# A change to a kernel

A Trainium2 kernel in Tile for eight cores. Each change is traced through the code before it is run; then its result is given, and at the end why.

## The inputs

From the reference program:

~~~python
kernel_name = 'mk_audio_tower_d1_tok_audfeat768_r4_4eade9'
~~~

The reference program's inputs, by name, type and shape, before any split over the cores:

~~~text
x: bfloat16 [128, 125, 192]
L0_tok_gamma: bfloat16 [192]
L0_tok_beta: bfloat16 [192]
L0_tok_w: bfloat16 [192]
L0_tok_b: bfloat16 [1]
L0_attn_w_qkv: bfloat16 [192, 2304]
L0_attn_w_out: bfloat16 [768, 192]
L0_attn_b_out: bfloat16 [192]
L0_ffn_shared_gate: bfloat16 [192, 384]
L0_ffn_shared_up: bfloat16 [192, 384]
L0_ffn_shared_down: bfloat16 [384, 192]
L0_ffn_routed_gate: bfloat16 [3, 192, 384]
L0_ffn_routed_up: bfloat16 [3, 192, 384]
L0_ffn_routed_down: bfloat16 [3, 384, 192]
L0_ffn_router_w: bfloat16 [192, 3]
L0_ffn_routing_bias: bfloat16 [3]
~~~

## The kernel

This version passes the check below. Lines that stand in the diff are not repeated here, as marked.

~~~python
import numpy as np
import ml_dtypes
from contextlib import ExitStack
import concourse.bass as bass
import concourse.tile as tile
from concourse import mybir
BF = mybir.dt.bfloat16
F32 = mybir.dt.float32
ACT = mybir.ActivationFunctionType
ALU = mybir.AluOpType
AX = mybir.AxisListType
ET = mybir.EngineType
NB, NT, KP, D = 16, 125, 87, 192
H, DH, E, I = 12, 64, 3, 384
HP = H // 2
INNER = H * DH
GB = 4
NG = NB // GB
GT = GB * KP
# ... lines 20 to 30 stand in the diff
    nc = tc.nc
    out = outs[0]
    x = ins["x"]
    ident_np = np.eye(128, dtype=np.float32).astype(ml_dtypes.bfloat16)
    iota_np = np.broadcast_to(np.arange(KP, dtype=np.float32), (128, KP)).astype(ml_dtypes.bfloat16)
    cb_np = np.concatenate([ident_np, iota_np], axis=1)
    tri_np = np.where(np.arange(NT)[None, :] < np.arange(128)[:, None], -1e-30, 0.0).astype(np.float32)
    cb_d = nc.inline_tensor(np.ascontiguousarray(cb_np), name="cbf")
    tri_d = nc.inline_tensor(tri_np, name="ctri")
# ... lines 40 to 53 stand in the diff
        x_sb = cp.tile([128, NB, D], BF, name="x_sb")
        gb = cp.tile([128, 3, D], BF, name="gb")
        b0 = cp.tile([128, 1], BF, name="b0")
        xv = x[:, :, :].rearrange("b n d -> n b d")
        def load_x(g):
            dma(out=x_sb[:NT, g * GB:(g + 1) * GB, :], in_=xv[:, g * GB:(g + 1) * GB, :])
        load_x(0)
        dma(out=gb[:, 0, :], in_=ins["L0_tok_gamma"][:].partition_broadcast(128))
        dma(out=gb[:, 1, :], in_=ins["L0_tok_w"][:].partition_broadcast(128))
        dma(out=cb[:, :], in_=cb_d[:, :])
        dma(out=tri[:, :], in_=tri_d[:, :])
        dma(out=gb[:, 2, :], in_=ins["L0_tok_beta"][:].partition_broadcast(128))
        dma(out=b0[:, :], in_=ins["L0_tok_b"][:].partition_broadcast(128))
        wqkv = cp.tile([128, 2, 3 * INNER], BF, name="wqkv")
        dma(out=wqkv[:, 0, :], in_=ins["L0_attn_w_qkv"][0:128, :])
        dma(out=wqkv[64:128, 1, :], in_=ins["L0_attn_w_qkv"][128:192, :])
        load_x(1)
        load_x(2)
        load_x(3)
# ... lines 73 to 80 stand in the diff
        dma(out=rw[0:64, 1, :], in_=rwd[128:192, :])
        dma(out=rw[64:128, 1, :], in_=rwd[0:64, :])
        dma(out=rw[:, 2, :], in_=rwd[64:192, :])
        rb = cp.tile([128, E], BF, name="rb")
        dma(out=rb[:, :], in_=ins["L0_ffn_routing_bias"][:].partition_broadcast(128))
        wgu = cp.tile([128, 2, 2, 4, I], BF, name="wgu")
        for j, nm in enumerate(("gate", "up")):
            s = ins["L0_ffn_shared_" + nm]
            r = ins["L0_ffn_routed_" + nm]
            dma(out=wgu[:, 0, j, 0, :], in_=s[0:128, :])
            dma(out=wgu[0:64, 1, j, 0, :], in_=s[128:192, :])
            dma(out=wgu[:, 0, j, 1:4, :], in_=r[:, 0:128, :].rearrange("e k i -> k e i"))
            dma(out=wgu[0:64, 1, j, 1:4, :], in_=r[:, 128:192, :].rearrange("e k i -> k e i"))
        wd = cp.tile([128, 4, 3, D], BF, name="wd")
# ... lines 95 to 112 stand in the diff
        bsum = cp.tile([128, 1], F32, name="bsum")
        csum = cp.tile([128, 1], F32, name="csum")
        STT(out=gw[:], in0=gb[:, 0, :], scalar=1.0, in1=gb[:, 1, :], op0=ALU.mult, op1=ALU.mult, accum_out=gsum[:])
        xn = cp.tile([128, NB, D], BF, name="xn")
# ... lines 117 to 144 stand in the diff
            if g == 0:
# ... lines 146 to 169 stand in the diff
            s3 = G[g]["s3"]
# ... lines 171 to 322 stand in the diff
            nc.vector.reciprocal(out=r[:n, 0], in_=r[:n, 1])
            nc.vector.tensor_reduce(out=m[:n, 0], in_=r[:n, 0], axis=AX.X, op=ALU.min)
            TT(out=r[:n, 1], in0=r[:n, 0], in1=m[:n, 0].to_broadcast([n, NCH, E]), op=ALU.not_equal)
            TT(out=m[:n, 1], in0=r[:n, 1, :, 1:2], in1=r[:n, 1, :, 2:3], op=ALU.mult)
            kp = r[:n, 2]
            TS(out=kp[:, :, 0:1], in0=m[:n, 1], scalar1=-1.0, scalar2=1.0, op0=ALU.mult, op1=ALU.add)
            STT(out=kp[:, :, 1:2], in0=m[:n, 1], scalar=1.0, in1=r[:n, 1, :, 2:3], op0=ALU.add, op1=ALU.subtract)
            nc.vector.tensor_copy(out=kp[:, :, 2:3], in_=r[:n, 1, :, 2:3])
            TT(out=r[:n, 1], in0=kp, in1=r[:n, 0], op=ALU.mult)
            nc.vector.tensor_reduce(out=m[:n, 0], in_=r[:n, 1], axis=AX.X, op=ALU.add)
            nc.vector.reciprocal(out=m[:n, 1], in_=m[:n, 0])
            G[g]["cw"] = cw = wk.tile([128, NCH, E], F32, name="cw")
            TT(out=cw[:n], in0=r[:n, 1], in1=m[:n, 1].to_broadcast([n, NCH, E]), op=ALU.mult)
        def gu_units(g):
# ... lines 337 to 377 stand in the diff
            for i, f in enumerate(a):
                f()
                while j < nb and (j + 1) * na <= (i + 1) * nb:
                    b[j]()
# ... lines 382 to 387 stand in the diff
        sel_a(1)
        q0 = qkv_units(0)
        for f in q0[:8]:
            f()
        sel_b(1)
# ... lines 393 to 421 stand in the diff
~~~

## The check

Each version is built for the chip and then run in the instruction-level simulator with its race detector on. The run must end, and the outputs must be finite and agree with the reference within bounds. A version can fail by a data race, a semaphore race, a deadlock, NaN or inf, wrong values, a read of memory that it has not written, or a refusal by the build. The simulator fills memory that was never written with NaN and refuses most reads of bytes that still belong to an earlier tile. Tile gives a tile its slot at its first write; tiles of one tag take their slots in the order in which the code first writes them, while other ready work may be reordered; a deadlock over slots is found when the kernel is built.

## Change 1, to the kernel above

~~~diff
--- before.py
+++ after.py
@@ -20,11 +20,8 @@
 CH = 116
 NCH = GT // CH
 EPS = 1e-5
-NBLK = HP * GB
-UB = 5
-NU = (NBLK + UB - 1) // UB
-TAB_A = "natural_log_exp_and_others"
-TAB_B = "silu_and_others"
+BIG = 1e26
+TAB = "exp_and_others"
 def input_shard_spec():
     return {"x": (("core_a", "core_b", "hbm"), None, None)}
 def kernel(tc, ins, outs):
@@ -40,14 +37,14 @@
     with ExitStack() as es:
         cp = es.enter_context(tc.sbuf_pool(name="const", bufs=1))
         wk = es.enter_context(tc.sbuf_pool(name="work", bufs=2))
-        pp = es.enter_context(tc.psum_pool(name="ps", bufs=4))
+        pp = es.enter_context(tc.psum_pool(name="ps", bufs=8))
         es.enter_context(tc.manual_schedule(engines={ET.PE, ET.Activation}))
         TT = nc.vector.tensor_tensor
         STT = nc.vector.scalar_tensor_tensor
         TS = nc.vector.tensor_scalar
         MM = nc.tensor.matmul
         def ps(dtype=F32):
-            return pp.tile([128, 2, 512 if dtype == F32 else 1024], dtype, name="ps2", tag="ps2")
+            return pp.tile([128, 512 if dtype == F32 else 1024], dtype, name="bank", tag="bank")
         dma = nc.sync.dma_start
         cb = cp.tile([128, 128 + KP], BF, name="cb")
         tri = cp.tile([128, NT], F32, name="tri")
@@ -73,8 +70,8 @@
         ident = cb[:, 0:128]
         iota = cb[:, 128:128 + KP]
         dma(out=x_sb[NT:NT + 1, :, :], in_=ins["L0_attn_b_out"][:].partition_broadcast(NB).unsqueeze(0))
-        wout = cp.tile([128, HP, D], BF, name="wout")
-        dma(out=wout[:, :, :], in_=ins["L0_attn_w_out"][:, :].rearrange("(a p) d -> p a d", p=128))
+        wo = cp.tile([128, HP, D], BF, name="wo")
+        dma(out=wo[:, :, :], in_=ins["L0_attn_w_out"][:, :].rearrange("(a p) d -> p a d", p=128))
         rw = cp.tile([128, 3, E], BF, name="rw")
         rwd = ins["L0_ffn_router_w"]
         dma(out=rw[:, 0, :], in_=rwd[0:128, :])
@@ -95,18 +92,26 @@
         dma(out=wd[:, 0, :, :], in_=ins["L0_ffn_shared_down"][:, :].rearrange("(a p) d -> p a d", p=128))
         dma(out=wd[:, 1:4, :, :].rearrange("p e a d -> p (e a) d"),
             in_=ins["L0_ffn_routed_down"][:, :, :].rearrange("e (a p) d -> p (e a) d", p=128))
-        ones = cp.tile([128, 64], BF, name="ones")
-        epst = cp.tile([128, 1], F32, name="epst")
+        ones = cp.tile([128, 1], BF, name="ones")
         P = cp.tile([128, NB, 2 * CH + KP], BF, name="P")
+        V1 = [cp.tile([128, GB, H, DH + 1], BF, name=f"V{i}") for i in range(2)]
+        zz = cp.tile([128, NB, 2, H], F32, name="zz")
+        fl = cp.tile([128, 1], F32, name="fl")
+        mhalf = cp.tile([128, GB], F32, name="mhalf")
+        nc.gpsimd.memset(mhalf[:, :], -0.5)
         nc.gpsimd.memset(P[96:128, 0:GB, CH:CH + KP], 1.0)
         nc.gpsimd.memset(wqkv[0:64, 1, :].bitcast(F32), 0.0)
+        nc.gpsimd.memset(V1[0][:, :, :, DH:], 1.0)
+        nc.gpsimd.memset(V1[1][:, :, :, DH:], 1.0)
         nc.gpsimd.memset(ones[:, :], 1.0)
-        nc.gpsimd.memset(epst[:, :], EPS)
+        nc.gpsimd.memset(fl[:, :], 0.0)
         nc.gpsimd.memset(P[96:128, GB:, CH:CH + KP], 1.0)
         nc.gpsimd.memset(P[:, :, 0:CH], 0.0)
         nc.gpsimd.memset(P[:, :, CH + KP:], 0.0)
         nc.gpsimd.memset(wgu[64:128, 1, :, :, :].bitcast(F32), 0.0)
-        nc.scalar.preload_act_table_set(TAB_A)
+        nc.gpsimd.tensor_scalar(out=wd[:].rearrange("p e a d -> p (e a d)"), in0=wd[:].rearrange("p e a d -> p (e a d)"),
+                                scalar1=0.5, scalar2=None, op0=ALU.mult)
+        nc.scalar.preload_act_table_set(TAB)
         gw = cp.tile([128, D], F32, name="gw")
         junk = cp.tile([128, D], F32, name="junk")
         gsum = cp.tile([128, 1], F32, name="gsum")
@@ -117,28 +122,23 @@
         rank = cp.tile([128, NB], F32, name="rank")
         sc = cp.tile([128, NB], F32, name="sc")
         rstd = cp.tile([128, NB], F32, name="rstd")
-        nmr = cp.tile([128, NB], F32, name="nmr")
+        mv = cp.tile([128, NB, 2], F32, name="mv")
         G = [dict() for _ in range(NG)]
-        def moments(t, st, n):
-            me, mo, ce, co = st[:n, :, 1], st[:n, :, 4], st[:n, :, 2], st[:n, :, 5]
-            TT(out=t[:n, 0], in0=me, in1=mo, op=ALU.add)
-            TT(out=t[:n, 1], in0=me, in1=mo, op=ALU.subtract)
-            TT(out=t[:n, 2], in0=ce, in1=co, op=ALU.add)
-            TT(out=t[:n, 1], in0=t[:n, 1], in1=t[:n, 1], op=ALU.mult)
-            STT(out=t[:n, 3], in0=t[:n, 1], scalar=D / 4.0, in1=t[:n, 2], op0=ALU.mult, op1=ALU.add)
+        def rsqrt(o, var, tmp):
+            nc.gpsimd.tensor_scalar(out=tmp, in0=var, scalar1=EPS, scalar2=None, op0=ALU.add)
+            nc.gpsimd.tensor_tensor(out=o, in0=tmp, in1=mhalf[:o.shape[0], 0:o.shape[1]], op=ALU.pow)
         def sel_a(g):
             bs = range(g * GB, (g + 1) * GB)
             gs = slice(g * GB, (g + 1) * GB)
             n = NT
             dot = wk.tile([128, GB], F32, name="dot")
             st = wk.tile([128, GB, 6], F32, name="st")
+            t = wk.tile([128, 6, GB], F32, name="tsm")
             for i, b in enumerate(bs):
                 nc.vector.bn_stats(out=st[:n, i, :], in_=x_sb[:n, b, :])
-            t = wk.tile([128, 10, GB], F32, name="tsm")
-            moments(t, st, n)
-            TS(out=t[:n, 4], in0=t[:n, 3], scalar1=1.0 / D, scalar2=EPS, op0=ALU.mult, op1=ALU.add)
-            nc.scalar.activation(out=t[:n, 5], in_=t[:n, 4], func=ACT.Ln)
-            nc.scalar.activation(out=t[:n, 6], in_=t[:n, 5], func=ACT.Exp, scale=-0.5)
+                nc.vector.bn_aggr(out=mv[:n, b, :], in_=st[:n, i, :])
+            mean, var = mv[:n, gs, 0], mv[:n, gs, 1]
+            rsqrt(t[:n, 0], var, t[:n, 5])
             for i, b in enumerate(bs):
                 STT(out=junk[:n], in0=x_sb[:n, b, :], scalar=1.0, in1=gw[:n], op0=ALU.mult, op1=ALU.mult,
                     accum_out=dot[:n, i:i + 1])
@@ -146,24 +146,23 @@
                 STT(out=junk[:], in0=gb[:, 2, :], scalar=1.0, in1=gb[:, 1, :], op0=ALU.mult, op1=ALU.mult,
                     accum_out=bsum[:])
                 TT(out=csum[:], in0=bsum[:], in1=b0[:], op=ALU.add)
-            TT(out=t[:n, 7], in0=t[:n, 6], in1=t[:n, 6], op=ALU.mult)
-            TT(out=t[:n, 7], in0=t[:n, 7], in1=t[:n, 4], op=ALU.mult)
-            TS(out=t[:n, 7], in0=t[:n, 7], scalar1=-0.5, scalar2=1.5, op0=ALU.mult, op1=ALU.add)
-            TT(out=rstd[:n, gs], in0=t[:n, 6], in1=t[:n, 7], op=ALU.mult)
-            STT(out=nmr[:n, gs], in0=t[:n, 0], scalar=-0.5, in1=rstd[:n, gs], op0=ALU.mult, op1=ALU.mult)
-            TT(out=t[:n, 8], in0=dot[:n, :], in1=rstd[:n, gs], op=ALU.mult)
-            STT(out=t[:n, 9], in0=nmr[:n, gs], scalar=gsum[:n, 0:1], in1=t[:n, 8], op0=ALU.mult, op1=ALU.add)
-            TS(out=sc[:n, gs], in0=t[:n, 9], scalar1=csum[:n, 0:1], scalar2=None, op0=ALU.add)
+                TS(out=gsum[:], in0=gsum[:], scalar1=-1.0, scalar2=None, op0=ALU.mult)
+            STT(out=t[:n, 3], in0=mean, scalar=gsum[:n, 0:1], in1=dot[:n, :], op0=ALU.mult, op1=ALU.add)
+            TT(out=t[:n, 1], in0=t[:n, 0], in1=t[:n, 0], op=ALU.mult)
+            STT(out=t[:n, 2], in0=var, scalar=EPS, in1=t[:n, 1], op0=ALU.add, op1=ALU.mult)
+            TS(out=t[:n, 2], in0=t[:n, 2], scalar1=-0.5, scalar2=1.5, op0=ALU.mult, op1=ALU.add)
+            TT(out=rstd[:n, gs], in0=t[:n, 0], in1=t[:n, 2], op=ALU.mult)
+            TT(out=t[:n, 4], in0=t[:n, 3], in1=rstd[:n, gs], op=ALU.mult)
+            TS(out=sc[:n, gs], in0=t[:n, 4], scalar1=csum[:n, 0:1], scalar2=None, op0=ALU.add)
             s3 = wk.tile([128, 3, GB], BF, name="s3")
             nc.vector.tensor_copy(out=s3[:n, 0], in_=sc[:n, gs])
-            TT(out=t[:n, 0], in0=sc[:n, gs], in1=s3[:n, 0], op=ALU.subtract)
-            nc.vector.tensor_copy(out=s3[:n, 1], in_=t[:n, 0])
-            TT(out=s3[:n, 2], in0=t[:n, 0], in1=s3[:n, 1], op=ALU.subtract)
+            TT(out=t[:n, 5], in0=sc[:n, gs], in1=s3[:n, 0], op=ALU.subtract)
+            nc.vector.tensor_copy(out=s3[:n, 1], in_=t[:n, 5])
+            TT(out=s3[:n, 2], in0=t[:n, 5], in1=s3[:n, 1], op=ALU.subtract)
             G[g]["s3"] = s3
-            if g > 0:
-                for i, b in enumerate(bs):
-                    nc.gpsimd.tensor_scalar(out=xn[:n, b, :], in0=x_sb[:n, b, :], scalar1=rstd[:n, b:b + 1],
-                                            scalar2=nmr[:n, b:b + 1], op0=ALU.mult, op1=ALU.add)
+            for i, b in enumerate(bs):
+                nc.gpsimd.tensor_scalar(out=xn[:n, b, :], in0=x_sb[:n, b, :], scalar1=mv[:n, b, 0:1],
+                                        scalar2=rstd[:n, b:b + 1], op0=ALU.subtract, op1=ALU.mult)
         def sel_b(g):
             bs = range(g * GB, (g + 1) * GB)
             n = NT
@@ -171,152 +170,159 @@
             srow = ps()
             for i, b in enumerate(bs):
                 for k in range(3):
-                    MM(srow[:n, 0, i * n:(i + 1) * n], lhsT=s3[:n, k, i:i + 1].to_broadcast([n, n]),
+                    MM(srow[:n, i * n:(i + 1) * n], lhsT=s3[:n, k, i:i + 1].to_broadcast([n, n]),
                        rhs=ident[:n, :n], start=(k == 0), stop=(k == 2))
-            if g == 0:
-                for i, b in enumerate(bs):
-                    nc.scalar.activation(out=xn[:n, b, :], in_=x_sb[:n, b, :], func=ACT.Identity,
-                                         scale=rstd[:n, b:b + 1], bias=nmr[:n, b:b + 1])
             jk = wk.tile([128, NT], BF, name="jk")
             for i, b in enumerate(bs):
-                STT(out=jk[:n], in0=srow[:n, 0, i * n:(i + 1) * n], scalar=sc[:n, b:b + 1], in1=tri[:n],
+                STT(out=jk[:n], in0=srow[:n, i * n:(i + 1) * n], scalar=sc[:n, b:b + 1], in1=tri[:n],
                     op0=ALU.subtract, op1=ALU.is_gt, accum_out=rank[:n, b:b + 1])
                 TS(out=P[:n, b, CH:CH + KP], in0=iota[:n], scalar1=rank[:n, b:b + 1], scalar2=None, op0=ALU.is_equal)
         def sel_c(g):
             n = NT
-            gx = ps()
-            for i in range(GB):
-                b = g * GB + i
-                sl = slice(i * KP, (i + 1) * KP)
-                MM(gx[:, 0, sl], lhsT=xn[:n, b, 0:128], rhs=P[:n, b, CH:CH + KP], start=True, stop=True)
-                MM(gx[:, 1, sl], lhsT=xn[:n, b, 64:192], rhs=P[:n, b, CH:CH + KP], start=True, stop=True)
             G[g]["xnT"] = xnT = wk.tile([128, 2, GT], BF, name="xnT")
-            nc.scalar.copy(out=xnT[:], in_=gx[:, :, 0:GT])
+            for k in range(2):
+                gx = ps()
+                for i in range(GB):
+                    b = g * GB + i
+                    MM(gx[:, i * KP:(i + 1) * KP], lhsT=xn[:n, b, k * 64:k * 64 + 128], rhs=P[:n, b, CH:CH + KP],
+                       start=True, stop=True)
+                if k == 0:
+                    nc.scalar.copy(out=xnT[:, k, :], in_=gx[:, 0:GT])
+                else:
+                    nc.vector.tensor_copy(out=xnT[:, k, :], in_=gx[:, 0:GT])
         def alloc_qkv(g):
             G[g]["qT"] = wk.tile([128, HP, GT], BF, name="qT")
             G[g]["kT"] = wk.tile([128, HP, GT], BF, name="kT")
-            G[g]["V"] = wk.tile([128, GB, INNER], BF, name="V")
             G[g]["oT"] = wk.tile([128, HP, GT], BF, name="oT")
         def qk_unit(g, p):
             xnT = G[g]["xnT"]
-            t = ps()
             for j in range(2):
+                t = ps()
                 e0 = j * INNER + p * 128
                 for k in range(2):
-                    MM(t[:, j, 0:GT], lhsT=wqkv[:, k, e0:e0 + 128], rhs=xnT[:, k, :], start=(k == 0), stop=(k == 1))
-            nc.scalar.copy(out=G[g]["qT"][:, p, :], in_=t[:, 0, 0:GT])
-            nc.vector.tensor_copy(out=G[g]["kT"][:, p, :], in_=t[:, 1, 0:GT])
+                    MM(t[:, 0:GT], lhsT=wqkv[:, k, e0:e0 + 128], rhs=xnT[:, k, :], start=(k == 0), stop=(k == 1))
+                if j == 0:
+                    nc.scalar.copy(out=G[g]["qT"][:, p, :], in_=t[:, 0:GT])
+                else:
+                    nc.vector.tensor_copy(out=G[g]["kT"][:, p, :], in_=t[:, 0:GT])
         def v_unit(g, b):
             xnT = G[g]["xnT"]
             bs = slice(b * KP, (b + 1) * KP)
-            t = ps()
             for j in range(2):
+                t = ps()
                 e0 = 2 * INNER + j * 384
                 for k in range(2):
-                    MM(t[:KP, j, 0:384], lhsT=xnT[:, k, bs], rhs=wqkv[:, k, e0:e0 + 384], start=(k == 0), stop=(k == 1))
-            nc.scalar.copy(out=G[g]["V"][:KP, b, :].rearrange("p (a e) -> p a e", a=2), in_=t[:KP, :, 0:384])
+                    MM(t[:KP, 0:384], lhsT=xnT[:, k, bs], rhs=wqkv[:, k, e0:e0 + 384], start=(k == 0), stop=(k == 1))
+                nc.scalar.copy(out=V1[g % 2][:KP, b, j * 6:(j + 1) * 6, 0:DH],
+                               in_=t[:KP, 0:384].rearrange("p (h d) -> p h d", h=6))
         def qkv_units(g):
             alloc_qkv(g)
             return [lambda p=p: qk_unit(g, p) for p in range(HP)] + [lambda b=b: v_unit(g, b) for b in range(GB)]
-        def at_r(g, u):
+        def at_r(g, u, mx=False):
             qT, kT = G[g]["qT"], G[g]["kT"]
-            blks = range(u * UB, min((u + 1) * UB, NBLK))
-            nb = len(blks)
-            T = ps()
-            for i, blk in enumerate(blks):
-                p, b = divmod(blk, GB)
-                bs = slice(b * KP, (b + 1) * KP)
+            b, hf = divmod(u, 2)
+            bs = slice(b * KP, (b + 1) * KP)
+            w = 3 * KP
+            def scores(T, a, bb, start):
+                for j in range(3):
+                    for par in range(2):
+                        r = slice(par * 64, par * 64 + 64)
+                        MM(T[par][:KP, j * KP:(j + 1) * KP], lhsT=a[r, hf * 3 + j, bs], rhs=bb[r, hf * 3 + j, bs],
+                           start=start, stop=True, skip_group_check=not start)
+            if mx:
+                S = [ps(), ps()]
+                scores(S, qT, kT, True)
+                nm = wk.tile([128, 2, 3], BF, name="nm", bufs=1)
                 for par in range(2):
-                    r = slice(par * 64, par * 64 + 64)
-                    MM(T[:KP, par, i * KP:(i + 1) * KP], lhsT=kT[r, p, bs], rhs=qT[r, p, bs], start=True, stop=True)
-            at = wk.tile([128, 2, UB * KP], BF, name="at", bufs=3)
-            nc.scalar.activation(out=at[:KP, :, 0:nb * KP], in_=T[:KP, :, 0:nb * KP], func=ACT.Exp, scale=DH ** -0.5)
+                    nc.vector.tensor_reduce(out=nm[:KP, par], in_=S[par][:KP, 0:w].rearrange("p (j m) -> p j m", j=3),
+                                            axis=AX.X, op=ALU.max, negate=True)
+            T = [ps(), ps()]
+            if mx:
+                for par in range(2):
+                    for j in range(3):
+                        MM(T[par][:KP, j * KP:(j + 1) * KP], lhsT=nm[:KP, par, j:j + 1].to_broadcast([KP, KP]),
+                           rhs=ident[:KP, :KP], start=(j == 0), stop=False, skip_group_check=True)
+            scores(T, kT, qT, not mx)
+            at = wk.tile([128, 2, w], BF, name="at", bufs=4)
+            for par in range(2):
+                nc.scalar.activation(out=at[:KP, par, :], in_=T[par][:KP, 0:w], func=ACT.Exp, scale=DH ** -0.5)
             G[g]["at", u] = at
         def at_c(g, u):
-            V, oT, at = G[g]["V"], G[g]["oT"], G[g]["at", u]
-            blks = range(u * UB, min((u + 1) * UB, NBLK))
-            w = len(blks) * KP
+            at = G[g]["at", u]
+            b, hf = divmod(u, 2)
             O = ps()
-            for i, blk in enumerate(blks):
-                p, b = divmod(blk, GB)
+            for j in range(3):
                 for par in range(2):
-                    h = 2 * p + par
-                    MM(O[par * 64:par * 64 + 64, 0, i * KP:(i + 1) * KP], lhsT=V[:KP, b, h * 64:(h + 1) * 64],
-                       rhs=at[:KP, par, i * KP:(i + 1) * KP], start=True, stop=True)
-            for par in range(2):
-                MM(O[par * 64:par * 64 + 64, 1, 0:w], lhsT=ones[:KP, :], rhs=at[:KP, par, 0:w], start=True, stop=True)
-            lz = wk.tile([128, UB * KP], F32, name="lz")
-            rz = wk.tile([128, UB * KP], F32, name="rz")
-            nc.scalar.activation(out=lz[:, 0:w], in_=O[:, 1, 0:w], func=ACT.Ln)
-            nc.scalar.activation(out=rz[:, 0:w], in_=lz[:, 0:w], func=ACT.Exp, scale=-1.0)
-            o0 = u * UB * KP
-            TT(out=oT[:].rearrange("p a n -> p (a n)")[:, o0:o0 + w], in0=O[:, 0, 0:w], in1=rz[:, 0:w], op=ALU.mult)
-        def attn_units(g):
-            units = [lambda: (at_r(g, 0), at_r(g, 1))]
-            for u in range(NU):
-                def f(u=u):
-                    at_c(g, u)
-                    if u + 2 < NU:
-                        at_r(g, u + 2)
-                units.append(f)
-            return units
-        def wout_units(g):
+                    i = 2 * j + par
+                    MM(O[:KP, i * (DH + 1):(i + 1) * (DH + 1)], lhsT=at[:KP, par, j * KP:(j + 1) * KP],
+                       rhs=V1[g % 2][:KP, b, hf * 6 + i, :], start=True, stop=True)
+            if hf == 0:
+                G[g]["o", b] = wk.tile([128, H, DH], BF, name="o", bufs=3)
+            Ov = O[:KP, 0:6 * (DH + 1)].rearrange("p (h d) -> p h d", h=6)
+            hs = slice(hf * 6, hf * 6 + 6)
+            z = zz[:KP, g * GB + b, :, hs]
+            nc.vector.tensor_copy(out=z[:, 0], in_=Ov[:, :, DH])
+            nc.vector.reciprocal(out=z[:, 1], in_=z[:, 0])
+            TT(out=G[g]["o", b][:KP, hs, :], in0=Ov[:, :, 0:DH], in1=z[:, 1].unsqueeze(2).to_broadcast([KP, 6, DH]), op=ALU.mult)
+        def at_x(g, b):
+            o = G[g]["o", b]
+            tp = ps(BF)
+            for p in range(HP):
+                nc.tensor.transpose(tp[:, p * KP:(p + 1) * KP], in_=o[:KP, 2 * p:2 * p + 2, :].rearrange("p h d -> p (h d)"),
+                                    identity=ident[:KP, :KP])
+            nc.scalar.copy(out=G[g]["oT"][:, :, b * KP:(b + 1) * KP], in_=tp[:, 0:HP * KP].rearrange("p (a n) -> p a n", a=HP))
+        def alloc_ffn(g):
+            G[g]["h"] = wk.tile([128, NCH, D], F32, name="h")
+            G[g]["hn"] = wk.tile([128, NCH, 2 * D], BF, name="hn", bufs=1)
+            G[g]["hnT"] = wk.tile([128, 3, GT], BF, name="hnT")
+            G[g]["lp"] = None
+        def wout(g, c):
+            n = CH
             hp = ps()
-            h = wk.tile([128, NCH, D], F32, name="h")
-            st = wk.tile([128, NCH, 6], F32, name="st2")
-            G[g]["h"], G[g]["st2"] = h, st
-            n = CH
-            def unit(c):
-                hs = hp[:n, c // 2, (c % 2) * D:(c % 2 + 1) * D]
-                t0 = g * GT + c * CH
-                bl = list(range(t0 // KP, (t0 + CH - 1) // KP + 1))
-                for i, b in enumerate(bl):
-                    o = CH + t0 - b * KP
-                    MM(hs, lhsT=P[:NT + 1, b, o:o + CH], rhs=x_sb[:NT + 1, b, :], start=(i == 0), stop=False)
-                for p in range(HP):
-                    MM(hs, lhsT=G[g]["oT"][:, p, c * CH:(c + 1) * CH], rhs=wout[:, p, :], start=False, stop=(p == HP - 1))
-                nc.scalar.copy(out=h[:n, c, :], in_=hs)
-                nc.vector.bn_stats(out=st[:n, c, :], in_=hs)
-            return [lambda c=c: unit(c) for c in range(NCH)]
-        def ln2(g):
+            hs = hp[:n, 0:D]
+            t0 = g * GT + c * CH
+            bl = list(range(t0 // KP, (t0 + CH - 1) // KP + 1))
+            for i, b in enumerate(bl):
+                o = CH + t0 - b * KP
+                MM(hs, lhsT=P[:NT + 1, b, o:o + CH], rhs=x_sb[:NT + 1, b, :], start=(i == 0), stop=False)
+            for p in range(HP):
+                MM(hs, lhsT=G[g]["oT"][:, p, c * CH:(c + 1) * CH], rhs=wo[:, p, :], start=False, stop=(p == HP - 1))
+            st = wk.tile([128, 6], F32, name="st2")
+            nc.vector.bn_stats(out=st[:n, :], in_=hs)
+            nc.scalar.copy(out=G[g]["h"][:n, c, :], in_=hs)
+            G[g]["st2"] = st
+        def ln_a(g, c):
             n = CH
             h, st = G[g]["h"], G[g]["st2"]
-            t = wk.tile([128, 8, NCH], F32, name="tsm2")
-            moments(t, st, n)
-            nc.scalar.activation(out=t[:n, 4], in_=t[:n, 3], func=ACT.Ln, scale=1.0 / D, bias=epst[:n, 0:1])
-            nc.scalar.activation(out=t[:n, 5], in_=t[:n, 4], func=ACT.Exp, scale=-0.5)
-            STT(out=t[:n, 6], in0=t[:n, 0], scalar=-0.5, in1=t[:n, 5], op0=ALU.mult, op1=ALU.mult)
-            hf = wk.tile([128, NCH, D], F32, name="hf", bufs=1)
-            hn = wk.tile([128, NCH, 2 * D], BF, name="hn", bufs=1)
-            G[g]["hn"] = hn
-            for c in range(NCH):
-                TS(out=hf[:n, c, :], in0=h[:n, c, :], scalar1=t[:n, 5, c:c + 1], scalar2=t[:n, 6, c:c + 1],
-                   op0=ALU.mult, op1=ALU.add)
-            nc.scalar.copy(out=hn[:n, :, 0:D], in_=hf[:n])
-            TT(out=hn[:n, :, D:], in0=hf[:n], in1=hn[:n, :, 0:D], op=ALU.subtract)
-        def tr(g):
-            n = CH
-            hn = G[g]["hn"]
+            m2 = wk.tile([128, 4], F32, name="m2")
+            nc.vector.bn_aggr(out=m2[:n, 0:2], in_=st[:n, :])
+            rsqrt(m2[:n, 2:3], m2[:n, 1:2], m2[:n, 3:4])
+            hf = wk.tile([128, D], F32, name="hf")
+            TS(out=hf[:n, :], in0=h[:n, c, :], scalar1=m2[:n, 0:1], scalar2=m2[:n, 2:3], op0=ALU.subtract, op1=ALU.mult)
+            G[g]["hf"] = hf
+        def ln_b(g, c):
+            n = CH
+            hn, hf = G[g]["hn"], G[g]["hf"]
+            nc.scalar.copy(out=hn[:n, c, 0:D], in_=hf[:n])
+            nc.gpsimd.tensor_tensor(out=hn[:n, c, D:], in0=hf[:n], in1=hn[:n, c, 0:D], op=ALU.subtract)
+        def tr(g, c):
+            n = CH
+            hn, hnT = G[g]["hn"], G[g]["hnT"]
             tp = ps(BF)
             for k in range(3):
-                for c in range(NCH):
-                    o = (k % 2) * GT + c * CH
-                    nc.tensor.transpose(tp[:, k // 2, o:o + CH], in_=hn[:n, c, k * 128:(k + 1) * 128],
-                                        identity=ident[:n, :n])
-            G[g]["hnT"] = hnT = wk.tile([128, 3, GT], BF, name="hnT")
-            nc.vector.tensor_copy(out=hnT[:, 0:2, :], in_=tp[:, 0, 0:2 * GT].rearrange("p (a t) -> p a t", a=2))
-            nc.vector.tensor_copy(out=hnT[:, 2, :], in_=tp[:, 1, 0:GT])
+                nc.tensor.transpose(tp[:, k * CH:(k + 1) * CH], in_=hn[:n, c, k * 128:(k + 1) * 128], identity=ident[:n, :n])
+            nc.vector.tensor_copy(out=hnT[:, :, c * CH:(c + 1) * CH], in_=tp[:, 0:3 * CH].rearrange("p (k n) -> p k n", k=3))
         def router(g):
             n = CH
             hnT = G[g]["hnT"]
             lp = ps()
             for c in range(NCH):
                 for k in range(3):
-                    MM(lp[:n, 0, c * E:(c + 1) * E], lhsT=hnT[:, k, c * CH:(c + 1) * CH], rhs=rw[:, k, :],
+                    MM(lp[:n, c * E:(c + 1) * E], lhsT=hnT[:, k, c * CH:(c + 1) * CH], rhs=rw[:, k, :],
                        start=(k == 0), stop=(k == 2))
             r = wk.tile([128, 4, NCH, E], F32, name="r")
             m = wk.tile([128, 2, NCH, 1], F32, name="m")
-            TT(out=r[:n, 0], in0=lp[:n, 0, 0:NCH * E].rearrange("p (c e) -> p c e", c=NCH),
+            TT(out=r[:n, 0], in0=lp[:n, 0:NCH * E].rearrange("p (c e) -> p c e", c=NCH),
                in1=rb[:n].unsqueeze(1).to_broadcast([n, NCH, E]), op=ALU.add)
             nc.scalar.activation(out=r[:n, 1], in_=r[:n, 0], func=ACT.Exp, scale=-1.0)
             TS(out=r[:n, 1], in0=r[:n, 1], scalar1=1.0, scalar2=None, op0=ALU.add)
@@ -337,41 +343,75 @@
             G[g]["hT"] = hT = wk.tile([128, 4, 3, GT], BF, name="hT")
             hnT = G[g]["hnT"]
             def unit(e, it):
-                gu = ps()
+                q = []
                 for j in range(2):
+                    q.append(ps())
                     for k in range(2):
-                        MM(gu[:, j, 0:GT], lhsT=wgu[:, k, j, e, it * 128:(it + 1) * 128], rhs=hnT[:, k, :],
+                        MM(q[j][:, 0:GT], lhsT=wgu[:, k, j, e, it * 128:(it + 1) * 128], rhs=hnT[:, k, :],
                            start=(k == 0), stop=(k == 1))
+                th = wk.tile([128, GT], F32, name="th")
                 sg = wk.tile([128, GT], BF, name="sg")
-                nc.scalar.activation(out=sg[:], in_=gu[:, 0, 0:GT], func=ACT.Silu)
-                TT(out=hT[:, e, it, :], in0=gu[:, 1, 0:GT], in1=sg[:], op=ALU.mult)
+                nc.scalar.activation(out=th[:], in_=q[0][:, 0:GT], func=ACT.Tanh, scale=0.5)
+                STT(out=sg[:], in0=th[:], scalar=1.0, in1=q[0][:, 0:GT], op0=ALU.add, op1=ALU.mult)
+                if (e * 3 + it) % 2:
+                    us = wk.tile([128, GT], BF, name="us")
+                    nc.scalar.copy(out=us[:], in_=q[1][:, 0:GT])
+                    nc.gpsimd.tensor_tensor(out=hT[:, e, it, :], in0=us[:], in1=sg[:], op=ALU.mult)
+                else:
+                    TT(out=hT[:, e, it, :], in0=q[1][:, 0:GT], in1=sg[:], op=ALU.mult)
             return [lambda e=e, it=it: unit(e, it) for e in range(4) for it in range(3)]
-        def dn_units(g):
+        def dn_units(g, last=False):
             hT, h, cw = G[g]["hT"], G[g]["h"], G[g]["cw"]
             n = CH
-            y = wk.tile([128, NCH, D], BF, name="y")
+            y = wk.tile([128, NCH * D + 2], BF, name="y")
+            yv = y[:, 0:NCH * D].rearrange("p (c d) -> p c d", c=NCH)
             def unit(c):
-                dn = ps()
+                dn = [ps(), ps()]
                 for e in range(4):
                     for it in range(3):
-                        MM(dn[:n, e // 2, (e % 2) * D:(e % 2 + 1) * D], lhsT=hT[:, e, it, c * CH:(c + 1) * CH],
+                        MM(dn[e // 2][:n, (e % 2) * D:(e % 2 + 1) * D], lhsT=hT[:, e, it, c * CH:(c + 1) * CH],
                            rhs=wd[:, e, it, :], start=(it == 0), stop=(it == 2))
                 a = wk.tile([128, D], F32, name="a")
-                TT(out=a[:n], in0=dn[:n, 0, 0:D], in1=h[:n, c, :], op=ALU.add)
+                TT(out=a[:n], in0=dn[0][:n, 0:D], in1=h[:n, c, :], op=ALU.add)
                 for e in range(1, 4):
-                    STT(out=(y[:n, c, :] if e == 3 else a[:n]), in0=dn[:n, e // 2, (e % 2) * D:(e % 2 + 1) * D],
+                    STT(out=(yv[:n, c, :] if e == 3 else a[:n]), in0=dn[e // 2][:n, (e % 2) * D:(e % 2 + 1) * D],
                         scalar=cw[:n, c, e - 1:e], in1=a[:n], op0=ALU.mult, op1=ALU.add)
-            return [lambda c=c: unit(c) for c in range(NCH)] + [lambda: send(g, y)]
-        def send(g, y):
-            ev = cp.tile([128, 8, NCH * D], BF, name=f"ev{g}")
-            with tc.collective(replica_groups=[list(range(8))], shared_outs=[ev[:CH]], sems=1) as cc:
+            us = [lambda c=c: unit(c) for c in range(NCH)]
+            if last:
+                return [lambda: flag(y)] + us + [lambda: send(g, y, NCH * D + 2)]
+            return us + [lambda: send(g, y)]
+        def flag(y):
+            am = wk.tile([128, 1], F32, name="am", bufs=1)
+            nc.vector.tensor_reduce(out=am[:KP], in_=zz[:KP].rearrange("p b a h -> p (b a h)"), axis=AX.X, op=ALU.max)
+            TS(out=fl[:KP], in0=am[:KP], scalar1=BIG, scalar2=0.0, op0=ALU.is_lt, op1=ALU.is_equal)
+            nc.vector.tensor_copy(out=y[:CH, NCH * D:], in_=fl[:CH].to_broadcast([CH, 2]))
+        def send(g, y, w=NCH * D):
+            ev = G[g]["ev"]
+            with tc.collective(replica_groups=[list(range(8))], shared_outs=[ev[:CH, :, 0:w]], sems=1) as cc:
                 (recv,) = cc.sems
-                inc = cc.remote_dma_broadcast_einops(ev[:CH], y[:CH].rearrange("p c d -> p (c d)"), remote_sem=recv,
+                inc = cc.remote_dma_broadcast_einops(ev[:CH, :, 0:w], y[:CH, 0:w], remote_sem=recv,
                                                      repeat="R p f -> S p R f")
-                cc.wait_inc(recv, inc, acquire=[ev[:CH]])
+                cc.wait_inc(recv, inc, acquire=[ev[:CH, :, 0:w]])
             ov = out[:, :, :].rearrange("b k d -> (b k) d").rearrange("(r g c p) d -> g r p c d", r=8, g=NG, c=NCH)
             for r in range(8):
-                dma(out=ov[g, r], in_=ev[:CH, r, :].rearrange("p (c d) -> p c d", c=NCH))
+                dma(out=ov[g, r], in_=ev[:CH, r, 0:NCH * D].rearrange("p (c d) -> p c d", c=NCH))
+        def tail_steps(g, mx=False):
+            alloc_ffn(g)
+            R = lambda u: at_r(g, u, mx)
+            C = lambda u: at_c(g, u)
+            X = lambda b: at_x(g, b)
+            W = lambda c: wout(g, c)
+            A = lambda c: ln_a(g, c)
+            B = lambda c: ln_b(g, c)
+            Tr = lambda c: tr(g, c)
+            seq = [
+                (R, 0, R, 1), (C, 0, R, 2), (C, 1, R, 3), (X, 0, C, 2, R, 4), (C, 3, R, 5), (X, 1, C, 4, R, 6),
+                (W, 0, C, 5, R, 7), (X, 2, C, 6, A, 0), (W, 1, C, 7, B, 0), (Tr, 0, A, 1), (X, 3, B, 1),
+                (W, 2, Tr, 1), (A, 2), (B, 2), (), (Tr, 2), (lambda _: router(g), 0)]
+            def run(st):
+                for i in range(0, len(st), 2):
+                    st[i](st[i + 1])
+            return [lambda st=st: run(st) for st in seq]
         def merge(a, b):
             na, nb = len(a), len(b)
             j = 0
@@ -382,6 +422,8 @@
                     j += 1
             for f in b[j:]:
                 f()
+        for g in range(NG):
+            G[g]["ev"] = cp.tile([128, 8, NCH * D + 2], BF, name=f"ev{g}")
         sel_a(0)
         sel_b(0)
         sel_c(0)
@@ -393,29 +435,36 @@
         for f in q0[8:]:
             f()
         sel_c(1)
-        nxt = qkv_units(1)
-        fill = nxt[:5]
-        nxt = nxt[5:]
         for g in range(NG):
-            merge(attn_units(g), fill)
-            for f in wout_units(g):
-                f()
-            ln2(g)
+            fill = []
+            if g > 0:
+                fill += gu_units(g - 1) + dn_units(g - 1)
             if g + 2 < NG:
-                sel_a(g + 2)
-            k = 6 if len(nxt) > 6 else len(nxt)
-            for f in nxt[:k]:
-                f()
-            tr(g)
-            if g + 2 < NG:
-                sel_b(g + 2)
-            router(g)
-            nc.scalar.preload_act_table_set(TAB_B)
-            merge(gu_units(g), nxt[k:])
-            if g + 2 < NG:
-                sel_c(g + 2)
-            nc.scalar.preload_act_table_set(TAB_A)
-            nxt = qkv_units(g + 2) if g + 2 < NG else []
-            fill = dn_units(g)
+                fill = [lambda: sel_a(g + 2)] + fill
+            if g + 1 < NG:
+                qk = qkv_units(g + 1)
+                fill += qk[:4]
+                if g + 2 < NG:
+                    fill += [lambda: sel_b(g + 2)]
+                fill += qk[4:]
+                if g + 2 < NG:
+                    fill += [lambda: sel_c(g + 2)]
+            merge(tail_steps(g), fill)
+        for f in gu_units(NG - 1):
+            f()
+        fill = dn_units(NG - 1, True)
         for f in fill:
             f()
+        bp = ps()
+        MM(bp[:1, 0:8], lhsT=ones[:CH, 0:1], rhs=G[NG - 1]["ev"][:CH, :, NCH * D:NCH * D + 1].rearrange("p r o -> p (r o)"),
+           start=True, stop=True)
+        bad = cp.tile([1, 1], mybir.dt.int32, name="bad")
+        nbf = cp.tile([1, 1], F32, name="nbf")
+        nc.vector.tensor_reduce(out=nbf[:], in_=bp[:1, 0:8], axis=AX.X, op=ALU.add)
+        nc.vector.tensor_copy(out=bad[:], in_=nbf[:])
+        nbad = nc.values_load(bad[:1, :1], min_val=0, max_val=8 * 128)
+        with tc.If(nbad > 0):
+            for g in range(NG):
+                sel_c(g)
+                for f in qkv_units(g) + tail_steps(g, True) + gu_units(g) + dn_units(g):
+                    f()
~~~

### Trace

1. The diff, in order.
 - Constants: NBLK, UB, NU, TAB_A, TAB_B go; BIG and TAB come.
 - PSUM: tag "ps2" (two banks, bufs=4) becomes "bank" (one bank, bufs=8).
 - wout becomes wo. New V1[2], zz, fl, mhalf; memsets of V1, fl, mhalf; wd scaled by 0.5.
 - sel_a: bn_aggr into mv, rsqrt on GpSimd. sel_b and sel_c use single banks.
 - Attention: units of (b, half), scores in T[0]/T[1], softmax sum as column DH of V1, new at_x transposes, optional mx path.
 - wout, ln_a, ln_b, tr work per chunk c. gu uses Tanh; dn uses two banks; new flag, send width and tail_steps.
 - Main loop: fill merged with tail_steps. At the end comes a flag matmul, values_load and a `tc.If` that repeats the pipeline.

2. PSUM count. 8 tiles × 2 KiB = 16 KiB per partition, all eight banks. The largest demand in one unit is at_r with mx: S[0], S[1], T[0], T[1], four banks. The readers of S follow scores directly, and those of T follow at once. Can PE stall on a later reader in its own order? The reader of each tile is issued inside the same unit, so eight slots suffice. The two row halves, `r = slice(par * 64, par * 64 + 64)`, write T[par], hence different banks. The Trainium skill's PSUM page warns of different row tiles in one bank; this layout keeps them apart.

3. New names and first writers.
 - V1: columns 0:64 come from v_unit, j=0 heads 0–5 and j=1 heads 6–11; column 64 comes from the memset.
 - zz: `z = zz[:KP, g * GB + b, :, hs]` covers b index 0..15, hf 0 and 1, both slots. flag reads zz[:KP] after all four tails, so every byte is written.
 - fl: memset on 128 rows, then rows 0–86 rewritten; `fl[:CH]` reads 116 rows.
 - y columns 576:578 are written by flag before send of width 578, and ev[3] column 576 is then received for all 8 r. These close.

4. Chunk order in tail_steps. W(0) covers tokens 0–115, blocks 0 and 1: X(0) is in step 4 and X(1) in step 6, ahead of W(0) in step 7. W(1) covers 116–231, blocks 1 and 2: X(2) precedes it. W(2) covers 232–347, blocks 2 and 3: X(3) precedes it. st2 runs W0, A0, W1, A1, W2, A2, never overwritten before use. hf runs A0, B0, A1, B1, A2, B2. Tag "at" has at most three live against bufs=4; tag "o" has at most two against bufs=3.

5. Late binding. `lambda: sel_a(g + 2)` reads the loop's g, but merge runs inside the same iteration. For g=1 the fill is gu_units(0) + dn_units(0). `G[0]["cw"]` was set by router(0) in the last step of tail(0), before dn_units(0) is called. The last main call, dn_units(3, True), also follows router(3). The main path binds the right cw each time.

6. Arithmetic. th = tanh(x/2); (th+1)·x is twice silu, and wd × 0.5 restores it. gsum is negated once, in g == 0, before its use as −mean·gsum; bsum and csum do not use it. Head index hf*6 + 2j + par equals 2p + par with p = hf*3 + j. These are consistent.

7. at_x: six transposes, 2-byte output, 87 columns each, at `tp[:, p * KP:(p + 1) * KP]`. For p=1 the start is slot 87, two bytes past a word boundary. Does each element land where named? The PSUM page says a 2-byte transpose writes pairs in one 4-byte word, the second taking the other half, so slot 87's partner lands in slot 86. On silicon this gives misplaced values. Whether the simulator models it is not shown, so this is a possible value fault only.

8. The If block is traced, even where never taken, because it too is built. The line is `for f in qkv_units(g) + tail_steps(g, True) + gu_units(g) + dn_units(g):`. Python evaluates all four calls before the first f runs.
 - qkv_units(0) makes new qT, kT, oT.
 - tail_steps(0, True) calls alloc_ffn: new h, hn, hnT.
 - gu_units(0) makes a new hT and takes the new hnT.
 - dn_units(0) runs `hT, h, cw = G[g]["hT"], G[g]["h"], G[g]["cw"]`. Who set cw at this moment? Only router does, by `G[g]["cw"] = cw = wk.tile([128, NCH, E], F32, name="cw")`, and in this pass router is a lambda in tail_steps that has not yet run. The captured cw is the main pass's tile.

9. Consequence for slots. "cw" is in pool wk, bufs=2, with no override. Main-pass writes are cw(0), cw(1), cw(2), cw(3). A tile's release depends on all its accessors. dn_units(0) in the If reads the old cw(0) through `scalar=cw[:n, c, e - 1:e]`, and likewise for g=1, 2, 3. So cw(0) and cw(1) stay held until the If. cw(2)'s first write, in router(2) in the main loop, needs one of the two slots.

10. Can a slot come free earlier? The If depends on nbad, from bp, from ev[3], from send(3), after dn(3), which needs cw(3), which follows cw(2). cw(2) waits for the release of cw(0) or cw(1); that waits for the If; the If waits for cw(3). The cycle closes on every schedule, since tiles of a tag are first written in code order. A branch not taken does not alter what is scheduled.

11. Other places. The flag is summed over all eight cores, so the branch direction is uniform. Inside the If, hT, h, hnT and xnT are rebound before use; cw alone is stale.

12. Weighing. The odd transposes are a value risk that the run would show only later. The stale cw makes a slot cycle certain at scheduling, before simulation. The forecast is a deadlock over the "cw" slots found by the build.

Verdict before the run: it deadlocks (chance of passing: 8 in 100).

### Result

The version deadlocked.

~~~text
concourse.bass_interp.DeadlockException: Deadlock detected!
Tile cw_2127 (needed by I-2128, InstTensorTensor from kernel.py::341) is waiting for a slot of tag 'cw' (without tag= or offset=, a tile's tag is its name) of pool 'work' (bufs=2); all of that tag's slots are held by cw_1515, cw_847.
Tile a_2625 (needed by I-2626, InstTensorTensor from kernel.py::375) is waiting for a slot of tag 'a' (without tag= or offset=, a tile's tag is its name) of pool 'work' (bufs=2); all of that tag's slots are held by a_2582, a_2601.
Tile bank_2838 (needed by I-2840, InstMatmult from kernel.py::372) is waiting for a slot of tag 'bank' (without tag= or offset=, a tile's tag is its name) of pool 'ps' (bufs=8); all of that tag's slots are held by bank_2568, bank_2569, bank_2587, bank_2588, bank_2611, bank_2612, bank_2819, bank_2820.
If the tiles on a line above must be live at the same time, raise bufs= for their tag or give some of them another tag.
Core 0, ins I-2584, InstTensorScalarPtr from kernel.py::377 deadlocked waiting for instruction I-2128, InstTensorTensor from kernel.py::341 to complete in instruction I-2584
Core 0, ins I-2585, InstTensorScalarPtr from kernel.py::377 deadlocked waiting for instruction I-2128, InstTensorTensor from kernel.py::341 to complete in instruction I-2585
Core 0, ins I-2585, InstTensorScalarPtr from kernel.py::377 deadlocked waiting for instruction I-2584, InstTensorScalarPtr from kernel.py::377 to complete in instruction I-2585
Core 0, ins I-2586, InstTensorScalarPtr from kernel.py::377 deadlocked waiting for instruction I-2585, InstTensorScalarPtr from kernel.py::377 to complete in instruction I-2586
Core 0, ins I-2605, InstT
~~~

## Trying a fix

Steps 8 to 10 found it: line 341's cw_2127 lacks a slot because cw_847 and cw_1515, groups 0 and 1, await readers in the If. Lines 375, 372 and 377 stall behind it. Each unit of `dn_units` must look up `cw` when it runs.

~~~diff
--- before.py
+++ after.py
@@ -362,9 +362,10 @@
             return [lambda e=e, it=it: unit(e, it) for e in range(4) for it in range(3)]
         def dn_units(g, last=False):
-            hT, h, cw = G[g]["hT"], G[g]["h"], G[g]["cw"]
+            hT, h = G[g]["hT"], G[g]["h"]
             n = CH
             y = wk.tile([128, NCH * D + 2], BF, name="y")
             yv = y[:, 0:NCH * D].rearrange("p (c d) -> p c d", c=NCH)
             def unit(c):
+                cw = G[g]["cw"]
                 dn = [ps(), ps()]
                 for e in range(4):
~~~

In the If, `router(g)` now rebinds `cw` before a down unit reads it, so no first-pass tile of that tag is held and bufs=2 suffices. No tile or byte is added. The deadlock may have hidden a value fault: the transposes of `at_x` start at odd 2-byte slots for odd p, and the simulator may model the paired write. The If's collectives are a smaller risk. Chance of passing: 66 in 100.

The patched version stopped with an error in the simulator.

~~~text
concourse.bass_interp.WorkerFailure: Worker process crashed during simulation: 1 (exit code 1), 2 (exit code 1), 3 (exit code 1), 4 (exit code 1), 5 (exit code 1), 6 (exit code 1), 7 (exit code 1), 8 (exit code 1)
Worker 1 raised ValueError: Offset 87 is not aligned to 4
(The other workers' errors are in this exception's `raised`, and on stderr.)
~~~

### A second try, on top of the first

The first cause held: the build finishes, so the cycle over `cw` is gone and a fault it hid now shows. The message names no line, only offset 87 and alignment 4. The likely source is `at_x`, whose bf16 transposes start at `p * KP`; for p=1 that is 87 elements, or 174 bytes, two past a word boundary. p=3 and p=5 start at 261 and 435, odd too. The transposes in `tr` start at multiples of 116, and the other PSUM writes at a pitch of 87 are fp32. The PSUM page of the Trainium skill says a 2-byte transpose writes whole 4-byte words, so each must start on one. A pitch of KP + 1 = 88 supplies that; the copy must take only the first 87 of each 88. Step 7 had doubted these starts.

~~~diff
--- before.py
+++ after.py
@@ -269,7 +269,8 @@
             tp = ps(BF)
             for p in range(HP):
-                nc.tensor.transpose(tp[:, p * KP:(p + 1) * KP], in_=o[:KP, 2 * p:2 * p + 2, :].rearrange("p h d -> p (h d)"),
+                nc.tensor.transpose(tp[:, p * (KP + 1):p * (KP + 1) + KP], in_=o[:KP, 2 * p:2 * p + 2, :].rearrange("p h d -> p (h d)"),
                                     identity=ident[:KP, :KP])
-            nc.scalar.copy(out=G[g]["oT"][:, :, b * KP:(b + 1) * KP], in_=tp[:, 0:HP * KP].rearrange("p (a n) -> p a n", a=HP))
+            nc.scalar.copy(out=G[g]["oT"][:, :, b * KP:(b + 1) * KP],
+                           in_=tp[:, 0:HP * (KP + 1)].rearrange("p (a n) -> p a n", a=HP)[:, :, 0:KP])
         def alloc_ffn(g):
             G[g]["h"] = wk.tile([128, NCH, D], F32, name="h")
~~~

Starts become 0, 88, 176, 264, 352 and 440, all multiples of 4 in elements and in bytes. Six strips take 528 of 1024 elements, still one bank. The count of 87 stays odd, so each strip's last word pairs with a zero in the spare slot, which the copy never reads. The risks are a simulator limit on odd counts and a later race or value fault, since no earlier run got past this point. Chance of passing: 70 in 100.

The patched version passed the check.

The passing run confirms both cures, each tested by its own run: the late lookup ended the deadlock, and the pitch of 88 ended the alignment error. It does not show whether the `tc.If` body was executed, and the patched version was not run on a chip. The patch adds no ordering and gives up no part of the change, only one unused slot per strip in `tp`.

## Why change 1 failed

The deciding rule for the deadlock is that a tile's release depends on all its accessors, those in the If included, whichever way the branch goes. What fixes the If's place is the code: `nbad` depends on `send` of group 3. Before the change nothing late read an old tile: `fill = dn_units(g)` was called after `router(g)` in the same iteration, and there was no second pass. In the main loop of the change, `dn_units(g - 1)` is called only after the previous tail has run, so those lines are safe.

The second fault has its own rule. By the PSUM page of the Trainium skill, a 2-byte transpose fills whole 4-byte words, so both elements of a pair land where they are named only if the pair is an aligned word. The simulator refuses the odd start instead of misplacing the values. Before the change the only printed transposes were those of `tr`, with even starts and an even count.

On a chip. The build stops while the instructions are being ordered, so no program exists and nothing reaches a chip.

The trace in hindsight. The forecast was right. Steps 8 to 10 decided it. Step 5 is incomplete where it says "For g=1 the fill is gu_units(0) + dn_units(0)": the fill also holds `sel_a(3)`, the `qkv_units(2)` units, `sel_b(3)` and `sel_c(3)`; its finding on `cw` stands. Step 7's odd transpose start is a second fault by the PSUM page. The first run stopped before it, and the simulator refused it once the deadlock was gone. The patched version does not have it: `p * (KP + 1)` makes every start even, and the zero paired with each 87th element falls in a pad slot that `[:, :, 0:KP]` skips.

To carry over. When a list of deferred steps is built by concatenating calls, check which of those calls read shared state immediately, before the deferred step that sets it has run. If they pick up an older tile, count its tag's slots up to that late read. A doubt noted on the way, such as an odd start of a 2-byte transpose, remains to be settled after the first fault is cured.
